# Split the final output tile of the last batch into two column halves across PE, VectorE and the store queue

A Trainium2 kernel in raw Bass, reviewed for correctness before it was run.

## The reference

~~~python
import numpy as np
import jax
import jax.numpy as jnp
def _softmax(x, axis=-1):
    return jax.nn.softmax(x, axis=axis)
def _gelu(x):
    return jax.nn.gelu(x, approximate=True)
def _silu(x):
    return jax.nn.silu(x)
def _sigmoid(x):
    return jax.nn.sigmoid(x)
def _layernorm(x, axis=-1, eps=1e-05):
    m = jnp.mean(x, axis=axis, keepdims=True)
    v = jnp.var(x, axis=axis, keepdims=True)
    return (x - m) / jnp.sqrt(v + eps)
def _scatter_add(tgt, idx, src, axis=0):
    return tgt.at[idx].add(src)
def _segment_sum(src, seg, n):
    return jax.ops.segment_sum(src, seg, n)
kernel_name = 'mk_xattn_seq_d1_seqx_r2_d3dc25'
def setup_inputs(seed: int=0):
    np.random.seed(seed)
    _w = jnp.asarray
    def _rec_inputs():
        import jax
        import jax.numpy as jnp
        _rk = jax.random.key(seed)
        x = -0.0003929 + 0.9999 * jax.random.normal(jax.random.fold_in(_rk, 1), (8, 512, 1024), jnp.float32)
        _lenS = 512 - jax.random.randint(jax.random.fold_in(_rk, 7), (8,), 0, max(1, 512 // 4) + 1, jnp.int32)
        _lenS2 = 512 - jax.random.randint(jax.random.fold_in(_rk, 8), (8,), 0, max(1, 512 // 4) + 1, jnp.int32)
        _ctx_2048P = jax.random.normal(jax.random.fold_in(_rk, 11), (8, 16, 1024), jnp.float32)
        _ctx_2048c = jax.random.dirichlet(jax.random.fold_in(_rk, 511), 0.3 * jnp.ones((16,), jnp.float32), (8, 512))
        _ctx_2048t = jnp.einsum('bsk,bkd->bsd', _ctx_2048c, _ctx_2048P)
        _ctx_2048t = _ctx_2048t * jax.lax.rsqrt(jnp.mean(jnp.square(_ctx_2048t)) + 1e-12) * 0.953939
        ctx_2048 = 2.81802e-05 + 1.00001 * (_ctx_2048t + 0.3 * jax.random.normal(jax.random.fold_in(_rk, 611), (8, 512, 1024), jnp.float32))
        return (x, ctx_2048)
    x, ctx_2048 = _rec_inputs()
    def _L0_xattn_setup():
        import jax, jax.numpy as jnp
        import numpy as np
        B, C1, C2, N = (8, 512, 512, 1024)
        D = C2 // 8
        key = jax.random.key(seed)
        ks = jax.random.split(key, 8)
        s1 = 1.0 / np.sqrt(C1)
        s2 = 1.0 / np.sqrt(C2)
        return {'x1': jax.random.normal(ks[0], (B, C1, N), jnp.float32), 'x2': jax.random.normal(ks[1], (B, C2, N), jnp.float32), 'Wq': jax.random.uniform(ks[2], (D, C1), jnp.float32, -s1, s1), 'bq': jax.random.uniform(ks[3], (D,), jnp.float32, -s1, s1), 'Wk': jax.random.uniform(ks[4], (D, C2), jnp.float32, -s2, s2), 'bk': jax.random.uniform(ks[5], (D,), jnp.float32, -s2, s2), 'Wv': jax.random.uniform(ks[6], (C1, C2), jnp.float32, -s2, s2), 'bv': jax.random.uniform(ks[7], (C1,), jnp.float32, -s2, s2)}
    _L0_xattn_all = _L0_xattn_setup()
    _L0_xattn_in = {k: v for k, v in _L0_xattn_all.items() if k in ('Wq', 'bq', 'Wk', 'bk', 'Wv', 'bv')}
    del _L0_xattn_all
    return {'x': x, 'ctx_2048': ctx_2048, 'L0_xattn_Wq': _L0_xattn_in['Wq'], 'L0_xattn_bq': _L0_xattn_in['bq'], 'L0_xattn_Wk': _L0_xattn_in['Wk'], 'L0_xattn_bk': _L0_xattn_in['bk'], 'L0_xattn_Wv': _L0_xattn_in['Wv'], 'L0_xattn_bv': _L0_xattn_in['bv']}
def reference(x, ctx_2048, L0_xattn_Wq, L0_xattn_bq, L0_xattn_Wk, L0_xattn_bk, L0_xattn_Wv, L0_xattn_bv):
    import jax
    import jax.numpy as jnp
    def _L0_xattn_ref(x1, x2, Wq, bq, Wk, bk, Wv, bv):
        import jax, jax.numpy as jnp
        import numpy as np
        B, C1, C2, N = (8, 512, 512, 1024)
        D = C2 // 8
        q = jnp.einsum('bcn,dc->bnd', x1, Wq) + bq
        k = jnp.einsum('bcn,dc->bdn', x2, Wk) + bk[:, None]
        v = jnp.einsum('bcn,dc->bdn', x2, Wv) + bv[:, None]
        attn = jax.nn.softmax(jnp.einsum('bnd,bdm->bnm', q, k), axis=2)
        attn_out = jnp.einsum('bcm,bnm->bcn', v, attn)
        return attn_out + x1
    x = _L0_xattn_ref(x, ctx_2048, L0_xattn_Wq, L0_xattn_bq, L0_xattn_Wk, L0_xattn_bk, L0_xattn_Wv, L0_xattn_bv)
    return x
_drawn_inputs = setup_inputs
def setup_inputs(seed=0):
    import zlib
    import numpy as np
    out = dict(_drawn_inputs(seed))
    spreads = {}
    factors = {'L0_xattn_bq': 2.746, 'L0_xattn_bk': 8.0}
    for name, (base, spread) in spreads.items():
        noise = np.random.default_rng([zlib.crc32(name.encode()), seed]).standard_normal(out[name].shape)
        drawn = base * np.exp(spread * noise) if base else spread * noise
        out[name] = jnp.asarray(drawn.astype(out[name].dtype))
    for name, factor in factors.items():
        out[name] = (out[name] * factor).astype(out[name].dtype)
    return out
~~~

## The kernel before

This version passed the check below.

~~~python
from contextlib import ExitStack
import concourse.bass as bass
from concourse import mybir
F32 = mybir.dt.float32
F32R = mybir.dt.float32r
ACT = mybir.ActivationFunctionType
ALU = mybir.AluOpType
AX_X = mybir.AxisListType.X
B, C, N, D = 8, 512, 1024, 64
P = 128
KT = C // P
CT = C // P
MT = N // P
HALVES = 2
NH = N // HALVES
NT = NH // P
ST = HALVES * NT
OG = HALVES * CT
ACC = MT + OG
BANKS = 4
OUTS = 4
Q = 32
NQ = P // Q
PAIRS = MT // 2
DVE_PAIRS = PAIRS // 2 + PAIRS
MOVED = NQ * NQ * 16
V_BANK0 = (0, 1, 2, 3, 0, 1, 0, 1)
def build(nc, x1_d, x2_d, wq_d, bq_d, wk_d, bk_d, wv_d, bv_d, out_d):
    with ExitStack() as ctx:
        def sb(name, shape, dt):
            return ctx.enter_context(nc.sbuf_tensor(name, shape, dt))
        def psum(name, shape):
            return ctx.enter_context(nc.psum_tensor(name, shape, F32))
        def sem(name):
            return ctx.enter_context(nc.semaphore(name))
        stage1 = sb("stage1", [P, KT, N], F32)
        stage2 = sb("stage2", [P, KT, N], F32)
        xs_hi = sb("xs_hi", [P, KT, N], F32R)
        xs_lo = sb("xs_lo", [P, KT, N], F32R)
        vt_hi = sb("vt_hi", [P, MT, C], F32R)
        vt_lo = sb("vt_lo", [P, MT, C], F32R)
        probs = sb("probs", [P, 2, N], F32)
        blocks = sb("blocks", [P, N // Q, NT, Q], F32)
        pt_raw = sb("pt_raw", [P, MT, NH], F32)
        pt_hi = sb("pt_hi", [P, MT, NH], F32R)
        pt_lo = sb("pt_lo", [P, MT, NH], F32R)
        q_st = sb("q_st", [P, N], F32R)
        k_hh = sb("k_hh", [P, N], F32R)
        k_ll = sb("k_ll", [P, N], F32R)
        cross = sb("cross", [D, N], F32)
        full = sb("full", [D, N], F32)
        o_sb = sb("o_sb", [P, OUTS, NH], F32)
        wv_hi = sb("wv_hi", [P, KT, C], F32R)
        wv_lo = sb("wv_lo", [P, KT, C], F32R)
        wq_s = sb("wq_s", [P, KT, P], F32R)
        wk_s = sb("wk_s", [P, KT, P], F32R)
        ident = sb("ident", [P, P], F32)
        bias_q = sb("bias_q", [D, 1], F32)
        bias_k = sb("bias_k", [D, 1], F32)
        bias_v = sb("bias_v", [P, CT], F32)
        negmax = sb("negmax", [P, ST], F32)
        rowsum = sb("rowsum", [P, ST], F32)
        inv = sb("inv", [P, ST], F32)
        wv_raw = pt_raw[:, 0:KT, :]
        wq_raw = pt_raw[:, KT, 0:KT * D].rearrange("p (k d) -> p k d", d=D)
        wk_raw = pt_raw[:, KT, KT * D:2 * KT * D].rearrange("p (k d) -> p k d", d=D)
        probs0 = blocks[:].rearrange("p a t r -> p (a t r)").rearrange("p (t n) -> p t n", t=NT)
        probs1 = pt_raw[:].rearrange("p (t a) n -> p t (a n)", t=NT)
        x0_hi = pt_hi[:].rearrange("p (k a) n -> p k (a n)", k=KT)
        x0_lo = pt_lo[:].rearrange("p (k a) n -> p k (a n)", k=KT)
        acc_ps = psum("acc_ps", [P, BANKS, NH])
        s_ps = psum("s_ps", [P, 2, 2, NH])
        s_wk = sem("s_wk")
        s_wq = sem("s_wq")
        s_bk = sem("s_bk")
        s_bqv = sem("s_bqv")
        s_wv = [sem(f"s_wv_{k}") for k in range(KT)]
        s_in1 = [sem(f"s_in1_{k}") for k in range(KT)]
        s_in2 = [sem(f"s_in2_{k}") for k in range(KT)]
        s_res = [sem(f"s_res_{i}") for i in range(OUTS)]
        s_out = [sem(f"s_out_{i}") for i in range(OUTS)]
        s_moved = sem("s_moved")
        s_zero = sem("s_zero")
        s_warm = sem("s_warm")
        s_head = sem("s_head")
        s_headhi = sem("s_headhi")
        s_headlo = sem("s_headlo")
        s_qa = sem("s_qa")
        s_qcross_a = sem("s_qcross_a")
        s_qsum_a = sem("s_qsum_a")
        s_qhi_a = sem("s_qhi_a")
        s_qlo_a = sem("s_qlo_a")
        s_ident = sem("s_ident")
        s_wkhi = sem("s_wkhi")
        s_wklo = sem("s_wklo")
        s_wqhi = sem("s_wqhi")
        s_wqlo = sem("s_wqlo")
        s_wvhi = sem("s_wvhi")
        s_wvlo = sem("s_wvlo")
        s_x1hi = sem("s_x1hi")
        s_x1lo_e = sem("s_x1lo_e")
        s_x1lo_o = sem("s_x1lo_o")
        s_x2hi = sem("s_x2hi")
        s_x2lo_e = sem("s_x2lo_e")
        s_x2lo_o = sem("s_x2lo_o")
        s_q = sem("s_q")
        s_k = sem("s_k")
        s_qcross = sem("s_qcross")
        s_kcross = sem("s_kcross")
        s_qsum = sem("s_qsum")
        s_ksum = sem("s_ksum")
        s_qhi = sem("s_qhi")
        s_qlo = sem("s_qlo")
        s_khi = sem("s_khi")
        s_klo = sem("s_klo")
        s_s = sem("s_s")
        s_max = sem("s_max")
        s_exp = sem("s_exp")
        s_inv = sem("s_inv")
        s_norm = sem("s_norm")
        s_blk = sem("s_blk")
        s_phi = sem("s_phi")
        s_plo = sem("s_plo")
        s_plo_odd = sem("s_plo_odd")
        s_used = sem("s_used")
        s_v = sem("s_v")
        s_vhi = sem("s_vhi")
        s_o = sem("s_o")
        s_acc = sem("s_acc")
        block = ctx.enter_context(nc.Block())
        def first_probs(t):
            return probs0[:, t, :] if t < NT else probs1[:, t - NT, :]
        def t_banks(t):
            return acc_ps[:, 2:4, :] if t < 2 else s_ps[:, t % 2, :, :]
        def turned(t):
            return t_banks(t).rearrange("p a (m r) -> p (a m) r", r=Q)
        def pt_tile(pt, t):
            return pt.rearrange("p m (i t r) -> p t (m i) r", i=NQ, t=NT)[:, t, :, :]
        def half_of(b, h):
            return b * HALVES + h
        @block.sync
        def _(sp):
            def load_x1(b, k):
                sp.dma_start(stage1[:, k, :], x1_d[b, k * P:(k + 1) * P, :]).then_inc(s_in1[k], 16)
            def load_x2(b, k):
                sp.dma_start(stage2[:, k, :], x2_d[b, k * P:(k + 1) * P, :]).then_inc(s_in2[k], 16)
            def residual(b, h, c):
                sp.dma_start(o_sb[:, c, :],
                             x1_d[b, c * P:(c + 1) * P, h * NH:(h + 1) * NH]).then_inc(s_res[c], 16)
            def next_residual(b, h, c):
                sp.wait_ge(s_out[c], half_of(b, h) * 16)
                residual(b, h, c)
            def store(b, h, c):
                sp.wait_ge(s_acc, b * ACC + BANKS + MT + h * CT + c + 1)
                sp.dma_start(out_d[b, c * P:(c + 1) * P, h * NH:(h + 1) * NH],
                             o_sb[:, c, :]).then_inc(s_out[c], 16)
            def move(b, h):
                sp.wait_ge(s_blk, half_of(b, h) * NT + NT)
                for i in range(NQ):
                    src = blocks[i * Q:(i + 1) * Q, :, :, :].rearrange("p (m j) t r -> p j m (t r)", j=NQ)
                    for j in range(NQ):
                        sp.dma_start(pt_raw[j * Q:(j + 1) * Q, :, i * P:(i + 1) * P],
                                     src[:, j, :, :]).then_inc(s_moved, 16)
            def next_x1(b, k):
                sp.wait_ge((s_x1lo_e, s_x1lo_o)[k % 2], b * 2 - 2 + k // 2 + 1)
                load_x1(b, k)
            def next_x2(b, k):
                sp.wait_ge((s_x2lo_e, s_x2lo_o)[k % 2], b * 2 - 2 + k // 2 + 1)
                load_x2(b, k)
            def batch(b, last):
                nb = b + 1
                if not last:
                    for k in range(KT):
                        next_x1(nb, k)
                    for k in (0, 2, 1, 3):
                        next_x2(nb, k)
                move(b, 1)
                store(b, 0, 0)
                store(b, 0, 1)
                next_residual(b, 1, 0)
                for c in (2, 3):
                    store(b, 0, c)
                    next_residual(b, 1, c - 1)
                store(b, 1, 0)
                next_residual(b, 1, 3)
                for c in range(1, CT):
                    store(b, 1, c)
                    if not last:
                        next_residual(nb, 0, c - 1)
                if not last:
                    move(nb, 0)
                    next_residual(nb, 0, CT - 1)
            def weight(k):
                sp.dma_start(wv_raw[:, k, :], wv_d[k * P:(k + 1) * P, :]).then_inc(s_wv[k], 16)
            sp.dma_start(stage2[:, 0, 0:NH], x2_d[0, 0:P, 0:NH]).then_inc(s_head, 16)
            weight(0)
            sp.dma_start(wk_raw, wk_d.rearrange("p (k d) -> p k d", d=D)).then_inc(s_wk, 16)
            sp.dma_start(stage2[:, 0, NH:N], x2_d[0, 0:P, NH:N]).then_inc(s_in2[0], 16)
            for k in range(1, KT):
                load_x2(0, k)
                weight(k)
            load_x1(0, 0)
            sp.dma_start(wq_raw, wq_d.rearrange("p (k d) -> p k d", d=D)).then_inc(s_wq, 16)
            for k in range(1, KT):
                load_x1(0, k)
                if k == 1:
                    sp.dma_start(bias_k[:], bk_d.rearrange("(d a) -> d a", a=1)).then_inc(s_bk, 16)
            sp.dma_start(bias_q[:], bq_d.rearrange("(d a) -> d a", a=1)).then_inc(s_bqv, 16)
            sp.dma_start(bias_v[:], bv_d.rearrange("(p c) -> p c", p=P)).then_inc(s_bqv, 16)
            for c in range(CT):
                residual(0, 0, c)
            with sp.Fori(0, B - 1) as b:
                batch(b, False)
            batch(B - 1, True)
            for i in range(OUTS):
                sp.wait_ge(s_out[i], 16 * B * HALVES)
        @block.gpsimd
        def _(pool):
            def low(out, src, hi):
                return nc.gpsimd.tensor_tensor(out, src, hi.bitcast(F32), ALU.subtract)
            nc.gpsimd.memset(ident[:], 0.0).then_inc(s_zero, 1)
            pool.wait_ge(s_zero, 1)
            nc.gpsimd.affine_select(out=ident[:], in_=ident[:], compare_op=ALU.not_equal, fill=1.0, base=0,
                                    pattern=[[-1, P]], channel_multiplier=1).then_inc(s_ident, 1)
            pool.wait_ge(s_wqhi, 1)
            low(wq_s[:, :, D:2 * D], wq_raw, wq_s[:, :, 0:D]).then_inc(s_wqlo, 1)
            def p_lo(b, j):
                pool.wait_ge(s_phi, half_of(b, 0) * PAIRS + j + 1)
                low(pt_lo[:, 2 * j:2 * j + 2, :], pt_raw[:, 2 * j:2 * j + 2, :],
                    pt_hi[:, 2 * j:2 * j + 2, :]).then_inc(s_plo_odd, 1)
            def x1_lo(b, k):
                pool.wait_ge(s_x1hi, b * KT + k + 1)
                low(xs_lo[:, k, :], stage1[:, k, :], xs_hi[:, k, :]).then_inc((s_x1lo_e, s_x1lo_o)[k % 2], 1)
            def rest(b):
                for i, k in enumerate((0, 2)):
                    pool.wait_ge(s_x2hi, b * KT + i + 1)
                    low(xs_lo[:, k, :], stage2[:, k, :], xs_hi[:, k, :]).then_inc(s_x2lo_e, 1)
                p_lo(b, 1)
                p_lo(b, 3)
            for k in range(KT - 1):
                x1_lo(1, k)
            rest(1)
            with pool.Fori(2, B) as b:
                x1_lo(b, 0)
                x1_lo(b, 2)
                rest(b)
        @block.scalar
        def _(act):
            def copy(out, in_):
                return nc.scalar.activation(out, in_, ACT.Copy)
            def round_x1(b, k):
                act.wait_ge(s_in1[k], b * 16 + 16)
                copy(xs_hi[:, k, :], stage1[:, k, :]).then_inc(s_x1hi, 1)
            def round_x2(b, k):
                act.wait_ge(s_in2[k], b * 16 + 16)
                copy(xs_hi[:, k, :], stage2[:, k, :]).then_inc(s_x2hi, 1)
            def cross_rows(slot):
                return copy(cross[:], s_ps[D:2 * D, slot, :, :].rearrange("p a n -> p (a n)"))
            def q_cross(b):
                act.wait_ge(s_q, b + 1)
                cross_rows(0).then_inc(s_qcross, 1)
            def first_q_cross():
                act.wait_ge(s_ksum, 1)
                act.wait_ge(s_qa, 1)
                copy(cross[:, 0:NH], s_ps[D:2 * D, 1, 0, :]).then_inc(s_qcross_a, 1)
                act.wait_ge(s_q, 1)
                copy(cross[:, NH:N], s_ps[D:2 * D, 1, 1, :]).then_inc(s_qcross, 1)
            def first_q_high_a():
                act.wait_ge(s_qsum_a, 1)
                copy(q_st[0:D, 0:NH], full[:, 0:NH]).then_inc(s_qhi_a, 1)
            def first_q_high_b():
                act.wait_ge(s_qsum, 1)
                copy(q_st[0:D, NH:N], full[:, NH:N]).then_inc(s_qhi, 1)
            def first_k_high(half):
                act.wait_ge(s_ksum, 1)
                copy(k_hh[half * D:(half + 1) * D, :], full[:]).then_inc(s_khi, 1)
            def first_k_lo_copy():
                act.wait_ge(s_klo, 1)
                copy(k_ll[D:2 * D, :], k_ll[0:D, :].bitcast(F32)).then_inc(s_klo, 1)
            def first_k_cross():
                act.wait_ge(s_k, 1)
                cross_rows(0).then_inc(s_kcross, 1)
            def q_high(b):
                act.wait_ge(s_qsum, b + 1)
                copy(q_st[0:D, :], full[:]).then_inc(s_qhi, 1)
            def k_cross(b):
                act.wait_ge(s_k, b + 1)
                cross_rows(1).then_inc(s_kcross, 1)
            def k_high(b):
                act.wait_ge(s_ksum, b + 1)
                for half in range(2):
                    copy(k_hh[half * D:(half + 1) * D, :], full[:]).then_inc(s_khi, 1)
            def first_exp(t):
                act.wait_ge(s_max, t + 1)
                nc.scalar.activation(first_probs(t), s_ps[:, t % 2, :, :].rearrange("p a n -> p (a n)"),
                                     ACT.Exp, bias=negmax[:, t:t + 1],
                                     accum_out=rowsum[:, t:t + 1]).then_inc(s_exp, 1)
            def first_normalise(t):
                act.wait_ge(s_inv, t + 1)
                nc.scalar.activation(first_probs(t), first_probs(t), ACT.Copy,
                                     scale=inv[:, t:t + 1]).then_inc(s_norm, 1)
            def exp(b, t):
                act.wait_ge(s_max, b * ST + t + 1)
                act.wait_ge(s_blk, b * ST + t - 1)
                nc.scalar.activation(probs[:, t % 2, :], s_ps[:, t % 2, :, :].rearrange("p a n -> p (a n)"),
                                     ACT.Exp, bias=negmax[:, t:t + 1],
                                     accum_out=rowsum[:, t:t + 1]).then_inc(s_exp, 1)
            def first_v_hi(m):
                act.wait_ge(s_v, m + 1)
                copy(vt_hi[:, m, :], acc_ps[:, V_BANK0[m], :]).then_inc(s_vhi, 1)
            def v_hi(b, m):
                act.wait_ge(s_v, b * MT + m + 1)
                copy(vt_hi[:, m, :], acc_ps[:, m % BANKS, :]).then_inc(s_vhi, 1)
            def p_hi(b, h, j):
                if j == 0:
                    act.wait_ge(s_moved, half_of(b, h) * MOVED)
                if j < PAIRS - 1:
                    act.wait_ge(s_used, half_of(b, h) * (PAIRS - 1) - (PAIRS - 1) + j + 1)
                else:
                    act.wait_ge(s_o, half_of(b, h) * CT)
                copy(pt_hi[:, 2 * j:2 * j + 2, :], pt_raw[:, 2 * j:2 * j + 2, :]).then_inc(s_phi, 1)
            def v_phase(b):
                v_hi(b, 1)
                exp(b, 4)
                v_hi(b, 2)
                exp(b, 5)
                v_hi(b, 3)
                p_hi(b, 0, 0)
                p_hi(b, 0, 1)
                v_hi(b, 4)
                p_hi(b, 0, 2)
                p_hi(b, 0, 3)
                v_hi(b, 5)
                exp(b, 6)
                v_hi(b, 6)
                v_hi(b, 7)
            def batch(b, last, first=False):
                nb = b + 1
                if first:
                    round_x1(nb, 2)
                    round_x1(nb, 3)
                else:
                    if not last:
                        round_x1(nb, 0)
                        round_x1(nb, 1)
                    exp(b, 7)
                    if not last:
                        round_x1(nb, 2)
                        round_x1(nb, 3)
                if not last:
                    q_cross(nb)
                    round_x2(nb, 0)
                    q_high(nb)
                    round_x2(nb, 2)
                    round_x2(nb, 1)
                    round_x2(nb, 3)
                for j in range(PAIRS):
                    p_hi(b, 1, j)
                if last:
                    return
                k_cross(nb)
                k_high(nb)
                for t in range(NT):
                    exp(nb, t)
                v_hi(nb, 0)
                v_phase(nb)
            def first_p_hi(t):
                act.wait_ge(s_blk, t + 1)
                copy(pt_tile(pt_hi, t), turned(t)).then_inc(s_phi, 1)
            def first_x2_hi(k):
                act.wait_ge(s_in2[k], 16)
                cols = slice(NH if k == 0 else 0, N)
                copy(xs_hi[:, k, cols], stage2[:, k, cols]).then_inc(s_x2hi, 1)
            def weight_hi(k):
                act.wait_ge(s_wv[k], 16)
                copy(wv_hi[:, k, :], wv_raw[:, k, :]).then_inc(s_wvhi, 1)
            def first_x1_hi(k):
                act.wait_ge(s_in1[k], 16)
                copy(x0_hi[:, k, :], stage1[:, k, :]).then_inc(s_x1hi, 1)
            act.wait_ge(s_head, 16)
            copy(xs_hi[:, 0, 0:NH], stage2[:, 0, 0:NH]).then_inc(s_headhi, 1)
            weight_hi(0)
            act.wait_ge(s_wk, 16)
            copy(wk_s[:, :, 0:D], wk_raw).then_inc(s_wkhi, 1)
            first_x2_hi(0)
            for k in range(1, KT):
                first_x2_hi(k)
                weight_hi(k)
            first_x1_hi(0)
            act.wait_ge(s_wq, 16)
            copy(wq_s[:, :, 0:D], wq_raw).then_inc(s_wqhi, 1)
            first_x1_hi(1)
            first_x1_hi(2)
            first_k_cross()
            first_v_hi(0)
            first_x1_hi(3)
            first_k_high(0)
            first_v_hi(1)
            first_k_high(1)
            first_v_hi(2)
            first_q_cross()
            first_q_high_a()
            first_k_lo_copy()
            first_q_high_b()
            first_v_hi(4)
            first_v_hi(3)
            first_exp(0)
            first_exp(1)
            first_v_hi(5)
            first_normalise(1)
            first_p_hi(0)
            first_exp(2)
            first_exp(3)
            first_v_hi(6)
            first_p_hi(1)
            first_p_hi(2)
            first_p_hi(3)
            first_v_hi(7)
            round_x1(1, 0)
            round_x1(1, 1)
            first_exp(4)
            first_exp(5)
            first_normalise(4)
            first_exp(6)
            first_normalise(5)
            first_exp(7)
            first_normalise(6)
            first_normalise(7)
            batch(0, False, first=True)
            with act.Fori(1, B - 1) as b:
                batch(b, False)
            batch(B - 1, True)
        @block.vector
        def _(dve):
            def sub(out, a, hi):
                return nc.vector.tensor_tensor(out, a, hi.bitcast(F32), ALU.subtract)
            def join(bias, slot):
                return nc.vector.scalar_tensor_tensor(
                    out=full[:], in0=s_ps[0:D, slot, :, :].rearrange("p a n -> p (a n)"), scalar=bias[:, 0:1],
                    in1=cross[:], op0=ALU.add, op1=ALU.add)
            def q_sum(b):
                dve.wait_ge(s_qcross, b + 1)
                join(bias_q, 0).then_inc(s_qsum, 1)
            def first_q_sum():
                dve.wait_ge(s_bqv, 2 * 16)
                dve.wait_ge(s_khi, 2)
                dve.wait_ge(s_klo, 1)
                dve.wait_ge(s_qcross_a, 1)
                nc.vector.scalar_tensor_tensor(
                    out=full[:, 0:NH], in0=s_ps[0:D, 1, 0, :], scalar=bias_q[:, 0:1], in1=cross[:, 0:NH],
                    op0=ALU.add, op1=ALU.add).then_inc(s_qsum_a, 1)
                dve.wait_ge(s_qcross, 1)
                nc.vector.scalar_tensor_tensor(
                    out=full[:, NH:N], in0=s_ps[0:D, 1, 1, :], scalar=bias_q[:, 0:1], in1=cross[:, NH:N],
                    op0=ALU.add, op1=ALU.add).then_inc(s_qsum, 1)
            def first_q_low_a():
                dve.wait_ge(s_qhi_a, 1)
                sub(q_st[D:2 * D, 0:NH], full[:, 0:NH], q_st[0:D, 0:NH]).then_inc(s_qlo_a, 1)
            def first_q_low_b():
                dve.wait_ge(s_qhi, 1)
                sub(q_st[D:2 * D, NH:N], full[:, NH:N], q_st[0:D, NH:N]).then_inc(s_qlo, 1)
            def first_k_low():
                dve.wait_ge(s_khi, 1)
                sub(k_ll[0:D, :], full[:], k_hh[0:D, :]).then_inc(s_klo, 1)
            def first_k_sum():
                dve.wait_ge(s_bk, 16)
                dve.wait_ge(s_kcross, 1)
                join(bias_k, 0).then_inc(s_ksum, 1)
            def q_low(b):
                dve.wait_ge(s_qhi, b + 1)
                sub(q_st[D:2 * D, :], full[:], q_st[0:D, :]).then_inc(s_qlo, 1)
            def k_sum(b):
                dve.wait_ge(s_kcross, b + 1)
                join(bias_k, 1).then_inc(s_ksum, 1)
            def k_low(b):
                for half in range(2):
                    dve.wait_ge(s_khi, b * 2 + half + 1)
                    sub(k_ll[half * D:(half + 1) * D, :], full[:], k_hh[0:D, :]).then_inc(s_klo, 1)
            def low_x1(b, k):
                dve.wait_ge(s_x1hi, b * KT + k + 1)
                sub(xs_lo[:, k, :], stage1[:, k, :], xs_hi[:, k, :]).then_inc(s_x1lo_o, 1)
            def low_x2(b, k):
                dve.wait_ge(s_x2hi, b * KT + (1 if k == 0 else 4 if k == 3 else 3))
                sub(xs_lo[:, k, :], stage2[:, k, :], xs_hi[:, k, :]).then_inc((s_x2lo_e, s_x2lo_o)[k % 2], 1)
            def neg_max(b, t):
                dve.wait_ge(s_s, b * ST + t + 1)
                nc.vector.tensor_reduce(negmax[:, t:t + 1], s_ps[:, t % 2, :, :].rearrange("p a n -> p (a n)"),
                                        AX_X, ALU.max, negate=True).then_inc(s_max, 1)
            def inverse(t):
                dve.wait_ge(s_exp, t + 1)
                nc.vector.reciprocal(inv[:, t:t + 1], rowsum[:, t:t + 1]).then_inc(s_inv, 1)
            def normalise(b, t):
                dve.wait_ge(s_exp, b * ST + t + 1)
                nc.vector.reciprocal(inv[:, t:t + 1], rowsum[:, t:t + 1]).then_inc(s_inv, 1)
                dve.wait_ge(s_inv, b * ST + t + 1)
                nc.vector.tensor_scalar(probs[:, t % 2, :], probs[:, t % 2, :], inv[:, t:t + 1], None,
                                        ALU.mult).then_inc(s_norm, 1)
            def first_normalise(t):
                inverse(t)
                dve.wait_ge(s_inv, t + 1)
                nc.vector.tensor_scalar(probs0[:, t, :], probs0[:, t, :], inv[:, t:t + 1], None,
                                        ALU.mult).then_inc(s_norm, 1)
            def first_turn(t):
                dve.wait_ge(s_norm, t + 1)
                nc.vector.transpose(blocks[:, :, t - NT, :],
                                    first_probs(t).rearrange("p (j r) -> p j r", r=Q)).then_inc(s_blk, 1)
            def turn(b, t):
                h, i = t // NT, t % NT
                if i == 0:
                    dve.wait_ge(s_moved, half_of(b, h) * MOVED - MOVED)
                dve.wait_ge(s_norm, b * ST + t + 1)
                nc.vector.transpose(blocks[:, :, i, :],
                                    probs[:, t % 2, :].rearrange("p (j r) -> p j r", r=Q)).then_inc(s_blk, 1)
            def first_v_lo(m):
                dve.wait_ge(s_vhi, {3: 5, 4: 4}.get(m, m + 1))
                sub(vt_lo[:, m, :], acc_ps[:, V_BANK0[m], :], vt_hi[:, m, :]).then_inc(s_acc, 1)
            def v_lo(b, m):
                dve.wait_ge(s_vhi, b * MT + m + 1)
                sub(vt_lo[:, m, :], acc_ps[:, m % BANKS, :], vt_hi[:, m, :]).then_inc(s_acc, 1)
            def p_lo(b, h, j):
                dve.wait_ge(s_phi, half_of(b, h) * PAIRS + j + 1)
                sub(pt_lo[:, 2 * j:2 * j + 2, :], pt_raw[:, 2 * j:2 * j + 2, :],
                    pt_hi[:, 2 * j:2 * j + 2, :]).then_inc(s_plo, 1)
            def out(b, h, c):
                dve.wait_ge(s_o, b * OG + h * CT + c + 1)
                dve.wait_ge(s_res[c], half_of(b, h) * 16 + 16)
                nc.vector.scalar_tensor_tensor(
                    out=o_sb[:, c, :], in0=acc_ps[:, c % BANKS, :], scalar=bias_v[:, c:c + 1],
                    in1=o_sb[:, c, :], op0=ALU.add, op1=ALU.add).then_inc(s_acc, 1)
            def v_phase(b):
                v_lo(b, 1)
                neg_max(b, 4)
                v_lo(b, 2)
                normalise(b, 4)
                neg_max(b, 5)
                v_lo(b, 3)
                normalise(b, 5)
                turn(b, 4)
                p_lo(b, 0, 0)
                v_lo(b, 4)
                neg_max(b, 6)
                p_lo(b, 0, 2)
                turn(b, 5)
                v_lo(b, 5)
                normalise(b, 6)
                v_lo(b, 6)
                neg_max(b, 7)
                turn(b, 6)
                v_lo(b, 7)
                normalise(b, 7)
            def batch(b, last, first=False):
                nb = b + 1
                dve.wait_ge(s_plo_odd, b * 2 + 2)
                if first:
                    first_turn(7)
                else:
                    turn(b, 7)
                if not last:
                    if first:
                        dve.wait_ge(s_x1lo_o, 3)
                    else:
                        low_x1(nb, 1)
                    low_x1(nb, 3)
                out(b, 0, 0)
                out(b, 0, 1)
                if not last:
                    dve.wait_ge(s_klo, nb * 2)
                    q_sum(nb)
                    q_low(nb)
                    low_x2(nb, 1)
                for j in range(PAIRS):
                    p_lo(b, 1, j)
                if not last:
                    low_x2(nb, 3)
                out(b, 0, 2)
                out(b, 0, 3)
                out(b, 1, 0)
                if not last:
                    dve.wait_ge(s_qlo, nb + 1)
                    k_sum(nb)
                    k_low(nb)
                out(b, 1, 1)
                if last:
                    out(b, 1, 2)
                    out(b, 1, 3)
                    return
                neg_max(nb, 0)
                normalise(nb, 0)
                neg_max(nb, 1)
                turn(nb, 0)
                out(b, 1, 2)
                normalise(nb, 1)
                neg_max(nb, 2)
                turn(nb, 1)
                normalise(nb, 2)
                neg_max(nb, 3)
                turn(nb, 2)
                out(b, 1, 3)
                normalise(nb, 3)
                turn(nb, 3)
                v_lo(nb, 0)
                v_phase(nb)
            def first_p_lo(t):
                dve.wait_ge(s_phi, t + 1)
                sub(pt_tile(pt_lo, t), turned(t), pt_tile(pt_hi, t)).then_inc((s_plo, s_plo_odd)[t % 2], 1)
            def first_x2_lo(k):
                dve.wait_ge(s_x2hi, k + 1)
                cols = slice(NH if k == 0 else 0, N)
                sub(xs_lo[:, k, cols], stage2[:, k, cols], xs_hi[:, k, cols]).then_inc(
                    (s_x2lo_e, s_x2lo_o)[k % 2], 1)
            def weight_lo(k):
                dve.wait_ge(s_wvhi, k + 1)
                sub(wv_lo[:, k, :], wv_raw[:, k, :], wv_hi[:, k, :]).then_inc(s_wvlo, 1)
            def first_x1_lo(k):
                dve.wait_ge(s_x1hi, k + 1)
                sub(x0_lo[:, k, :], stage1[:, k, :], x0_hi[:, k, :]).then_inc((s_x1lo_e, s_x1lo_o)[k % 2], 1)
            nc.vector.memset(probs[:, 0, 0:NH], 0.0).then_inc(s_warm, 1)
            nc.vector.memset(negmax[:], 0.0).then_inc(s_acc, BANKS)
            dve.wait_ge(s_headhi, 1)
            sub(xs_lo[:, 0, 0:NH], stage2[:, 0, 0:NH], xs_hi[:, 0, 0:NH]).then_inc(s_headlo, 1)
            weight_lo(0)
            dve.wait_ge(s_wkhi, 1)
            sub(wk_s[:, :, D:2 * D], wk_raw, wk_s[:, :, 0:D]).then_inc(s_wklo, 1)
            first_x2_lo(0)
            for k in range(1, KT):
                first_x2_lo(k)
                weight_lo(k)
            for k in range(KT - 1):
                first_x1_lo(k)
            first_k_sum()
            first_v_lo(0)
            first_x1_lo(3)
            first_v_lo(1)
            first_k_low()
            first_q_sum()
            first_q_low_a()
            first_v_lo(2)
            first_v_lo(4)
            neg_max(0, 0)
            neg_max(0, 1)
            first_v_lo(3)
            first_normalise(0)
            first_q_low_b()
            inverse(1)
            neg_max(0, 2)
            first_v_lo(5)
            neg_max(0, 3)
            first_p_lo(0)
            first_normalise(2)
            first_normalise(3)
            first_v_lo(6)
            first_p_lo(1)
            first_p_lo(2)
            first_p_lo(3)
            first_v_lo(7)
            neg_max(0, 4)
            neg_max(0, 5)
            inverse(4)
            neg_max(0, 6)
            inverse(5)
            first_turn(4)
            neg_max(0, 7)
            first_turn(5)
            inverse(6)
            inverse(7)
            first_turn(6)
            batch(0, False, first=True)
            with dve.Fori(1, B - 1) as b:
                batch(b, False)
            batch(B - 1, True)
        @block.tensor
        def _(pe):
            def project_tile(weights, hi, lo, slot, k, by_rows=False):
                for part, x in enumerate((hi, lo)):
                    for h in range(HALVES):
                        cols = x[:, k, h * NH:(h + 1) * NH]
                        if by_rows:
                            cols = cols.rearrange("p (i t r) -> p t i r", i=NQ, t=NT)
                        mm = nc.tensor.matmul(s_ps[:, slot, h, :], weights[:, k, :], cols,
                                              start=(k == 0 and part == 0), stop=(k == KT - 1 and part == 1))
                return mm
            def scores(t):
                rows = q_st[:, t * P:(t + 1) * P]
                for h in range(HALVES):
                    cols = slice(h * NH, (h + 1) * NH)
                    nc.tensor.matmul(s_ps[:, t % 2, h, :], rows, k_hh[:, cols], start=True, stop=False)
                    mm = nc.tensor.matmul(s_ps[:, t % 2, h, :], rows, k_ll[:, cols], start=False, stop=True)
                mm.then_inc(s_s, 1)
            def scores_first(b, t):
                if t == 0:
                    pe.wait_ge(s_qsum, b + 1)
                    pe.wait_ge(s_qlo, b + 1)
                    pe.wait_ge(s_klo, b * 2 + 2)
                else:
                    pe.wait_ge(s_ksum, b + 1)
                scores(t)
            def scores_next(b, t):
                pe.wait_ge(s_exp, b * ST + t - 1)
                scores(t)
            def v_tile(m, k):
                cols = slice(m * P, (m + 1) * P)
                for x, w in ((xs_hi, wv_hi), (xs_hi, wv_lo), (xs_lo, wv_hi)):
                    mm = nc.tensor.matmul(acc_ps[:, m % BANKS, :], x[:, k, cols], w[:, k, :],
                                          start=(k == 0 and w is wv_hi and x is xs_hi),
                                          stop=(k == KT - 1 and x is xs_lo))
                return mm
            def v_group(b, m, part=None):
                if part != 1:
                    pe.wait_ge(s_acc, b * ACC + m + 1)
                for k in range(KT // 2 if part == 1 else 0, KT // 2 if part == 0 else KT):
                    mm = v_tile(m, k)
                if part != 0:
                    mm.then_inc(s_v, 1)
            def out_part(b, h, c, m):
                if m == 0:
                    pe.wait_ge(s_acc, b * ACC + MT + h * CT + c + 1)
                if c == 0:
                    if h == 0:
                        pe.wait_ge(s_acc, b * ACC + BANKS + m + 1)
                    if m % 2 == 0:
                        j = m // 2
                        if h == 1:
                            pe.wait_ge(s_plo, b * DVE_PAIRS + PAIRS // 2 + j + 1)
                        elif j % 2 == 0:
                            pe.wait_ge(s_plo, b * DVE_PAIRS + j // 2 + 1)
                        else:
                            pe.wait_ge(s_plo_odd, b * 2 + j // 2 + 1)
                cols = slice(c * P, (c + 1) * P)
                for v, p in ((vt_hi, pt_hi), (vt_hi, pt_lo), (vt_lo, pt_hi)):
                    mm = nc.tensor.matmul(acc_ps[:, c % BANKS, :], v[:, m, cols], p[:, m, :],
                                          start=(m == 0 and v is vt_hi and p is pt_hi),
                                          stop=(m == MT - 1 and v is vt_lo))
                if m == MT - 1:
                    mm.then_inc(s_o, 1)
                elif c == CT - 1 and m % 2:
                    mm.then_inc(s_used, 1)
            def q_next(b):
                pe.wait_ge(s_exp, b * ST - 1)
                for k in range(KT):
                    pe.wait_ge((s_x1lo_e, s_x1lo_o)[k % 2], b * 2 + k // 2 + 1)
                    mm = project_tile(wq_s, xs_hi, xs_lo, 0, k, by_rows=True)
                mm.then_inc(s_q, 1)
            def k_next(b):
                pe.wait_ge(s_exp, b * ST)
                for k in range(KT):
                    pe.wait_ge((s_x2lo_e, s_x2lo_o)[k % 2], b * 2 + k // 2 + 1)
                    mm = project_tile(wk_s, xs_hi, xs_lo, 1, k)
                mm.then_inc(s_k, 1)
            def v_phase(b):
                for m in range(1, MT):
                    v_group(b, m)
                    if m in (1, 2, 4, 5):
                        scores_next(b, NT + (1, 2, 4, 5).index(m))
            def batch(b, last, first=False):
                nb = b + 1
                for c in range(CT):
                    for m in range(MT):
                        if first and (c, m) == (0, 1):
                            scores(5)
                        if first and (c, m) == (0, 3):
                            scores_next(0, 6)
                        if first and (c, m) == (0, 5):
                            scores_next(0, 7)
                        if (c, m) == (2, 0) and not last:
                            q_next(nb)
                        out_part(b, 0, c, m)
                for c in range(CT):
                    for m in range(MT):
                        if not last:
                            if (c, m) == (1, 0):
                                k_next(nb)
                            if (c, m) == (2, 3):
                                scores_first(nb, 0)
                            if (c, m) == (2, 6):
                                scores_first(nb, 1)
                            if (c, m) == (3, 1):
                                scores_next(nb, 2)
                            if (c, m) == (3, 5):
                                scores_next(nb, 3)
                        out_part(b, 1, c, m)
                if last:
                    return
                v_group(nb, 0)
                v_phase(nb)
            def first_turn(t):
                pe.wait_ge(s_norm, t + 1)
                if t == 0:
                    pe.wait_ge(s_acc, BANKS + 5)
                elif t == 1:
                    pe.wait_ge(s_plo, 1)
                for m in range(MT):
                    mm = nc.tensor.transpose(t_banks(t)[:, m // NT, (m % NT) * P:(m % NT + 1) * P],
                                             probs0[:, t, m * P:(m + 1) * P], ident[:])
                mm.then_inc(s_blk, 1)
            def first_k(k, part):
                for h in range(HALVES):
                    mm = nc.tensor.matmul(s_ps[:, 0, h, :], wk_s[:, k, :],
                                          (xs_hi, xs_lo)[part][:, k, h * NH:(h + 1) * NH],
                                          start=(k == 0 and part == 0), stop=(k == KT - 1 and part == 1))
                return mm
            def first_v_term(k, x, w):
                for m in range(BANKS):
                    nc.tensor.matmul(acc_ps[:, m, :], x[:, k, m * P:(m + 1) * P], w[:, k, :],
                                     start=(k == 0 and x is xs_hi and w is wv_hi), stop=False)
            def first_v_last(m):
                k = KT - 1
                for x, w in ((xs_hi, wv_hi), (xs_lo, wv_hi), (xs_hi, wv_lo)):
                    mm = nc.tensor.matmul(acc_ps[:, m, :], x[:, k, m * P:(m + 1) * P], w[:, k, :],
                                          start=False, stop=(w is wv_lo))
                mm.then_inc(s_v, 1)
            def first_v_group(m, part=None):
                if part != 1:
                    pe.wait_ge(s_acc, BANKS + (1, 2, 4, 6)[m - 4])
                for k in range(KT // 2 if part == 1 else 0, KT // 2 if part == 0 else KT):
                    for x, w in ((xs_hi, wv_hi), (xs_hi, wv_lo), (xs_lo, wv_hi)):
                        mm = nc.tensor.matmul(acc_ps[:, V_BANK0[m], :], x[:, k, m * P:(m + 1) * P], w[:, k, :],
                                              start=(k == 0 and x is xs_hi and w is wv_hi),
                                              stop=(k == KT - 1 and x is xs_lo))
                if part != 0:
                    mm.then_inc(s_v, 1)
            def first_q(k):
                pe.wait_ge((s_x1lo_e, s_x1lo_o)[k % 2], k // 2 + 1)
                for h in range(HALVES):
                    for part, x in enumerate((x0_hi, x0_lo)):
                        cols = x[:, k, h * NH:(h + 1) * NH].rearrange("p (i t r) -> p t i r", i=NQ, t=NT)
                        mm = nc.tensor.matmul(s_ps[:, 1, h, :], wq_s[:, k, :], cols,
                                              start=(k == 0 and part == 0), stop=(k == KT - 1 and part == 1))
                    if k == KT - 1:
                        mm.then_inc((s_qa, s_q)[h], 1)
            pe.wait_ge(s_warm, 1)
            for i in range(2):
                nc.tensor.matmul(s_ps[:, 1, i, :], probs[:, 0, 0:P], probs[:, 0, 0:NH], start=True, stop=True)
            pe.wait_ge(s_acc, BANKS)
            pe.wait_ge(s_headhi, 1)
            pe.wait_ge(s_wvhi, 1)
            first_v_term(0, xs_hi, wv_hi)
            pe.wait_ge(s_headlo, 1)
            first_v_term(0, xs_lo, wv_hi)
            pe.wait_ge(s_wvlo, 1)
            first_v_term(0, xs_hi, wv_lo)
            pe.wait_ge(s_wklo, 1)
            pe.wait_ge(s_x2hi, 1)
            first_k(0, 0)
            pe.wait_ge(s_x2lo_e, 1)
            first_k(0, 1)
            for k in (1, 2):
                pe.wait_ge(s_x2hi, k + 1)
                first_k(k, 0)
                pe.wait_ge(s_wvhi, k + 1)
                first_v_term(k, xs_hi, wv_hi)
                pe.wait_ge((s_x2lo_e, s_x2lo_o)[k % 2], k // 2 + 1)
                first_k(k, 1)
                first_v_term(k, xs_lo, wv_hi)
                pe.wait_ge(s_wvlo, k + 1)
                first_v_term(k, xs_hi, wv_lo)
            pe.wait_ge(s_x2hi, KT)
            first_k(KT - 1, 0)
            pe.wait_ge(s_x2lo_o, 2)
            first_k(KT - 1, 1).then_inc(s_k, 1)
            pe.wait_ge(s_wvlo, KT)
            for m in range(BANKS):
                first_v_last(m)
            pe.wait_ge(s_wqlo, 1)
            first_q(0)
            first_q(1)
            first_q(2)
            first_q(3)
            first_v_group(4)
            first_v_group(5, part=0)
            pe.wait_ge(s_klo, 2)
            pe.wait_ge(s_qlo_a, 1)
            scores(0)
            pe.wait_ge(s_qsum, 1)
            scores(1)
            first_v_group(5, part=1)
            scores_next(0, 2)
            first_v_group(6, part=0)
            pe.wait_ge(s_ident, 1)
            first_turn(0)
            scores_next(0, 3)
            first_v_group(6, part=1)
            first_v_group(7, part=0)
            first_turn(1)
            first_turn(2)
            first_turn(3)
            first_v_group(7, part=1)
            pe.wait_ge(s_qlo, 1)
            pe.wait_ge(s_plo, 2)
            scores(4)
            pe.wait_ge(s_plo_odd, 2)
            batch(0, False, first=True)
            with pe.Fori(1, B - 1) as b:
                batch(b, False)
            batch(B - 1, True)
_INS = ["x", "ctx_2048", "L0_xattn_Wq", "L0_xattn_bq", "L0_xattn_Wk", "L0_xattn_bk", "L0_xattn_Wv", "L0_xattn_bv"]
def kernel(**inputs):
    import numpy as _np
    import concourse.bacc as _bacc
    from concourse import mybir as _mybir
    from concourse.bass_utils import run_bass_kernel_spmd as _run
    nc = _bacc.Bacc("TRN2", target_bir_lowering=False, num_devices=1, dynamic_dma_scratch_size=2048)
    arrays, args = {}, []
    for name in _INS:
        a = _np.asarray(inputs[name])
        if a.ndim == 2:
            a = a.T
        if name in ("L0_xattn_Wq", "L0_xattn_Wk"):
            a = a.reshape(KT, P, D).transpose(1, 0, 2).reshape(P, KT * D)
        if name == "L0_xattn_bv":
            a = a.reshape(CT, P).T.reshape(C)
        a = _np.ascontiguousarray(a)
        arrays[f"in_{name}_dram"] = a
        args.append(nc.dram_tensor(f"in_{name}_dram", a.shape, _mybir.dt.from_np(a.dtype), kind="ExternalInput").ap())
    out = nc.dram_tensor("out_dram", (B, C, N), F32, kind="ExternalOutput").ap()
    build(nc, *args, out)
    r = _run(nc, [arrays], core_ids=[0])
    return r.results[0]["out_dram"]
~~~

## The change

The change shortens the tail of the kernel. The last output tile (batch 7, second row half, last channel tile) is computed as two 256-column halves, each with its own complete accumulation over the eight key tiles. VectorE can then add bias and residual to the first half, and the sync queue can store it, while TensorE still computes the second half. The semaphore counts on `s_o`, `s_acc` and `s_out[3]` each grow by one step to cover the extra piece.

~~~diff
--- before.py
+++ after.py
@@ -183,9 +183,16 @@
                     next_residual(b, 1, c - 1)
                 store(b, 1, 0)
                 next_residual(b, 1, 3)
                 for c in range(1, CT):
-                    store(b, 1, c)
+                    if last and c == CT - 1:
+                        for part in range(2):
+                            cols = slice(part * NH // 2, (part + 1) * NH // 2)
+                            sp.wait_ge(s_acc, b * ACC + BANKS + MT + CT + c + part + 1)
+                            sp.dma_start(out_d[b, c * P:(c + 1) * P, NH + cols.start:NH + cols.stop],
+                                         o_sb[:, c, cols]).then_inc(s_out[c], 16)
+                    else:
+                        store(b, 1, c)
                     if not last:
                         next_residual(nb, 0, c - 1)
                 if not last:
                     move(nb, 0)
@@ -212,9 +219,9 @@
             with sp.Fori(0, B - 1) as b:
                 batch(b, False)
             batch(B - 1, True)
             for i in range(OUTS):
-                sp.wait_ge(s_out[i], 16 * B * HALVES)
+                sp.wait_ge(s_out[i], 16 * B * HALVES + (16 if i == OUTS - 1 else 0))
         @block.gpsimd
         def _(pool):
             def low(out, src, hi):
                 return nc.gpsimd.tensor_tensor(out, src, hi.bitcast(F32), ALU.subtract)
@@ -526,8 +533,16 @@
                 dve.wait_ge(s_res[c], half_of(b, h) * 16 + 16)
                 nc.vector.scalar_tensor_tensor(
                     out=o_sb[:, c, :], in0=acc_ps[:, c % BANKS, :], scalar=bias_v[:, c:c + 1],
                     in1=o_sb[:, c, :], op0=ALU.add, op1=ALU.add).then_inc(s_acc, 1)
+            def last_out(b, part):
+                c = CT - 1
+                cols = slice(part * NH // 2, (part + 1) * NH // 2)
+                dve.wait_ge(s_o, b * OG + CT + c + part + 1)
+                dve.wait_ge(s_res[c], half_of(b, 1) * 16 + 16)
+                nc.vector.scalar_tensor_tensor(
+                    out=o_sb[:, c, cols], in0=acc_ps[:, c % BANKS, cols], scalar=bias_v[:, c:c + 1],
+                    in1=o_sb[:, c, cols], op0=ALU.add, op1=ALU.add).then_inc(s_acc, 1)
             def v_phase(b):
                 v_lo(b, 1)
                 neg_max(b, 4)
                 v_lo(b, 2)
@@ -581,9 +596,10 @@
                     k_low(nb)
                 out(b, 1, 1)
                 if last:
                     out(b, 1, 2)
-                    out(b, 1, 3)
+                    last_out(b, 0)
+                    last_out(b, 1)
                     return
                 neg_max(nb, 0)
                 normalise(nb, 0)
                 neg_max(nb, 1)
@@ -733,8 +749,20 @@
                 if m == MT - 1:
                     mm.then_inc(s_o, 1)
                 elif c == CT - 1 and m % 2:
                     mm.then_inc(s_used, 1)
+            def last_out_part(b):
+                c = CT - 1
+                pe.wait_ge(s_acc, b * ACC + MT + CT + c + 1)
+                for part in range(2):
+                    cols = slice(part * NH // 2, (part + 1) * NH // 2)
+                    for m in range(MT):
+                        for v, p in ((vt_hi, pt_hi), (vt_hi, pt_lo), (vt_lo, pt_hi)):
+                            mm = nc.tensor.matmul(acc_ps[:, c % BANKS, cols], v[:, m, c * P:(c + 1) * P],
+                                                  p[:, m, cols],
+                                                  start=(m == 0 and v is vt_hi and p is pt_hi),
+                                                  stop=(m == MT - 1 and v is vt_lo))
+                    mm.then_inc(s_o, 1)
             def q_next(b):
                 pe.wait_ge(s_exp, b * ST - 1)
                 for k in range(KT):
                     pe.wait_ge((s_x1lo_e, s_x1lo_o)[k % 2], b * 2 + k // 2 + 1)
@@ -776,10 +804,12 @@
                             if (c, m) == (3, 1):
                                 scores_next(nb, 2)
                             if (c, m) == (3, 5):
                                 scores_next(nb, 3)
-                        out_part(b, 1, c, m)
+                        if not last or c < CT - 1:
+                            out_part(b, 1, c, m)
                 if last:
+                    last_out_part(b)
                     return
                 v_group(nb, 0)
                 v_phase(nb)
             def first_turn(t):
~~~

## The check

The check is the build for the chip, then a run in the instruction-level simulator with its race detector on. The run must end, and the outputs must be finite and agree with the reference within bounds. The ways it can end:

A. it passes
B. a data race: two accesses to the same memory (SBUF, PSUM or DRAM) that nothing orders, a PSUM bank conflict among them
C. a semaphore race: a wait that different increments can meet, or an increment or clear that is not ordered with a wait and can change what the wait sees
D. deadlock or hang: instructions wait on each other for ever, whether the build finds the cycle, the simulator stops, or the run times out
E. NaN or inf turns up in an output or on the way
F. wrong values: finite, but they differ from the reference by more than the check allows
G. a read of memory that was never written or still holds another tile's data, or an access out of bounds
H. the build refuses the kernel: no space, an operand or instruction that the hardware rules do not allow, or a check of the builder such as low-precision accumulation
I. the chip stops the program with an error

## The review, before the run

**PSUM bank 3 in the tail (least trusted).** `acc_ps` is `[P, BANKS, NH]` in fp32, so each `acc_ps[:, c, :]` is exactly one 2 KiB bank. `last_out_part` writes both halves to `acc_ps[:, c % BANKS, cols]` with c = 3. Part 0 takes columns 0–255 and part 1 takes columns 256–511 of the same bank, on all 128 partitions.

The last matmul of part 0 does `mm.then_inc(s_o, 1)`, which brings `s_o` to 64. PE then goes straight into the 24 matmuls of part 1. The only wait in the function, `pe.wait_ge(s_acc, b * ACC + MT + CT + c + 1)`, stands before the `part` loop.

VectorE's `last_out(b, 0)` waits for `s_o >= 7*8+4+3+0+1 = 64`. It then reads `acc_ps[:, 3, 0:256]`. Nothing orders that read against part 1's writes, and making the two overlap is the purpose of the split.

The columns are disjoint, but the Trainium skill's PSUM page says a collision goes by bank and 32-partition quadrant. It reports a TensorE write against a VectorE access as an error even when the columns differ. All four quadrants are shared here.

The earlier code avoids this. `first_q` also splits by half, but its halves are `s_ps[:, 1, 0, :]` and `s_ps[:, 1, 1, :]`, which are two banks. Elsewhere `out_part` returns to a bank only after a wait proves that its previous reader finished. No such line covers part 1.

**Written bits.** Part 1's first matmul has `start=True`, which clears the bits of the whole bank but not its data. Part 0 has already issued its last accumulating matmul, so no sum is lost. Values should be right if the overlap is ignored.

**Entry to bank 3.** The PE wait is `7*16+8+4+3+1 = 128`. `s_acc` reaches 4+112+8+4 = 128 at `out(7, 0, 3)`, the previous reader of bank 3. Safe.

**`s_o`.** Seven earlier groups of batch 7 bring it to 63, and the halves give 64 and 65. `last_out` waits for 64 and 65. The largest other wait is VectorE's 63 in `out(7, 1, 2)`, and ACT's largest is `half_of(b, h) * CT` = 60. Safe.

**`s_acc`.** `out(7, 1, 2)` brings it to 131, and the halves give 132 and 133. The store waits are `112+4+8+4+3+part+1` = 132 and 133. Only VectorE increments it. Safe.

**`s_out[3]`.** There are fifteen whole stores plus two halves, so 17 × 16 = 272, and the final wait is 256 + 16. Both half stores share the semaphore, but no wait comes between them and 272 needs both in full. The last residual's wait for 240 comes before them. Safe.

**`s_used`.** `last_out_part` drops the three increments of half 15. The largest wait in `p_hi` is `15*3-3+2+1 = 45`, which halves 0–14 supply. Safe.

**Operands of the last tile.** The `s_plo` waits for half 1 stand at c = 0 in `out_part`, which still runs. All of `pt_hi`, `pt_lo`, `vt_hi` and `vt_lo` is therefore ready by c = 3. Nothing rewrites them in the last batch.

**`o_sb`.** The residual is guarded by `s_res[3] >= 256`. The store of columns 0–255 may run beside VectorE's write of 256–511, but those bytes are disjoint, and SBUF has no bank rule like PSUM's. Safe.

**Shapes and numerics.** Slices are 0:256 and 256:512, and the output columns are 512:768 and 768:1024. Each column sums the same 24 terms in the same order as before. The loop guard `if not last or c < CT - 1` skips exactly the replaced tile. No deadlock: PE's part 1 waits on nobody.

The open question is whether the race detector tracks PSUM by bank or by exact bytes. Given the hardware rule and the certain overlap, a bank conflict is the likely report.

A 0.19, B 0.73, C 0.02, D 0.01, E 0.01, F 0.01, G 0.01, H 0.01, I 0.01

Forecast: B

## The result

The version failed with a data race.

~~~text
PsumBankConflict: PSUM bank conflict (core 0): DVE READ(acc_ps) and the earlier PE WRITE(acc_ps) both use PSUM bank 3, partitions 0-31, and nothing orders them: the earlier instruction is PE instruction #2870 and engine DVE is only synchronized with PE instructions through #2850. Two engines may not access one 2048-byte PSUM bank within the same 32-partition quadrant at the same time, reads included and whether or not their bytes overlap (here partitions 0-127 on PE and 0-127 on DVE): the bank is one single-ported RAM per partition and the hardware does not arbitrate. On trn2 the NEFF runs to completion and NRT reports TRAINIUM_NC_ERROR_TYPE_PSUM_COLLISION (NRT_EXEC_COMPLETED_WITH_ERR, code 1004), a colliding read can return corrupted data and a colliding Activation or DVE write is mostly dropped; measured for every pairing of a PE write, an Activation read or write and a DVE read or write in one block, clean across quadrants and across banks. Order the two with a semaphore wait, or put them on different banks. (neuron-cc's scheduler fences such pairs, in a pass concourse does not run; Tile serializes the accesses to each PSUM bank.)
Prior Instruction I-2609 :  PE Matmult out=[dt.float32@acc_ps_set+1792:[[2048, 128], [1, 256]]] in=[dt.float32r@pt_lo_set+3328:[[4096, 128], [1, 256]], dt.float32r@vt_hi_set+3456:[[4096, 128], [1, 128]]] start_tensor_calc=False stop_tensor_calc=False tile_size=(128, 128) tile_position=(0, 0) 
Current Instruction I-1223 : DVE TensorScalarPtr wait:S[s_res_3]>=256 out=[dt.float32@o_sb_set+1536:[[2048, 128], [1, 256]]] in=[dt.float32@acc_ps_set+1536:[[2048, 128], [1, 256]], dt.float32@bias_v_set+3:[[4, 128], [1, 1]], dt.float32@o_sb_set+1536:[[2048, 128], [1, 256]]] op0=AluOpType.add reverse0=False op1=AluOpType.add reverse1=False apply_transpose=False is_tensor_scalar_addr=False is_scalar_tensor_tensor=True is_tensor_tensor_scan=False negate_second_output=False  update:S[s_acc]++1
~~~

## The repair

A later version passed the same check. Against the failing version:

~~~diff
--- before.py
+++ after.py
@@ -136,6 +136,8 @@
             return t_banks(t).rearrange("p a (m r) -> p (a m) r", r=Q)
         def pt_tile(pt, t):
             return pt.rearrange("p m (i t r) -> p t (m i) r", i=NQ, t=NT)[:, t, :, :]
+        def last_bank(part):
+            return acc_ps[:, CT - 1, 0:NH // 2] if part == 0 else s_ps[:, 0, 0, 0:NH // 2]
         def half_of(b, h):
             return b * HALVES + h
         @block.sync
@@ -540,7 +542,7 @@
                 dve.wait_ge(s_o, b * OG + CT + c + part + 1)
                 dve.wait_ge(s_res[c], half_of(b, 1) * 16 + 16)
                 nc.vector.scalar_tensor_tensor(
-                    out=o_sb[:, c, cols], in0=acc_ps[:, c % BANKS, cols], scalar=bias_v[:, c:c + 1],
+                    out=o_sb[:, c, cols], in0=last_bank(part), scalar=bias_v[:, c:c + 1],
                     in1=o_sb[:, c, cols], op0=ALU.add, op1=ALU.add).then_inc(s_acc, 1)
             def v_phase(b):
                 v_lo(b, 1)
@@ -757,7 +759,7 @@
                     cols = slice(part * NH // 2, (part + 1) * NH // 2)
                     for m in range(MT):
                         for v, p in ((vt_hi, pt_hi), (vt_hi, pt_lo), (vt_lo, pt_hi)):
-                            mm = nc.tensor.matmul(acc_ps[:, c % BANKS, cols], v[:, m, c * P:(c + 1) * P],
+                            mm = nc.tensor.matmul(last_bank(part), v[:, m, c * P:(c + 1) * P],
                                                   p[:, m, cols],
                                                   start=(m == 0 and v is vt_hi and p is pt_hi),
                                                   stop=(m == MT - 1 and v is vt_lo))
~~~

## Which parts matter

Each of these was run through the same check:

- only the part of the repair at lines 139 to 139 (from `def half_of(b, h):`) of the failing version: failed with a data race, as before
- the repair without its part at lines 543 to 543 (from `out=o_sb[:, c, cols], in0=acc_ps[:, c % BANKS, cols], scalar=bias_v[:,`) of the failing version: gave wrong values ("output 0 (8, 512, 1024): relative error 4.990e-02 (under 2e-2 is asked for); farthest at (7, 416, 958): 2.381369113922119 for -1.1789578199386597")
- the repair without its part at lines 760 to 760 (from `mm = nc.tensor.matmul(acc_ps[:, c % BANKS, cols], v[:, m, c * P:(c + 1`) of the failing version: failed with a data race, as before

## Why

**The fault.** The two column halves of the last tile share one PSUM bank, and the engines are allowed to work on them at once. The lines are `mm = nc.tensor.matmul(acc_ps[:, c % BANKS, cols], v[:, m, c * P:(c + 1) * P],` on PE and `in0=acc_ps[:, c % BANKS, cols]` on VectorE. With c = 3, both halves lie in the single 2048-byte bank 3.

**The order of events.**
- The last matmul of part 0 raises `s_o` to 64, which is all that `last_out(7, 0)` needs from PE.
- The only wait in `last_out_part` stands before the `part` loop, so PE goes straight on to write columns 256–511 of bank 3.
- VectorE then reads columns 0–255 of the same bank on the same partitions. The bytes differ, but the bank and the quadrants are the same.

**The message fits this count.**
- The DVE input `acc_ps_set+1536` is 3 × 512, the start of bank 3, with 256 columns. This is part 0's read.
- The PE output `acc_ps_set+1792` is 256 columns further on, so it belongs to part 1.
- The PE inputs `pt_lo_set+3328` (6 × 512 + 256) and `vt_hi_set+3456` (6 × 512 + 384) give m = 6, c = 3 and the middle of the three terms. That is matmul 6 × 3 + 2 = 20 of part 1.
- The message places the write at `#2870` and DVE's knowledge of PE at `#2850`, a distance of 20. If each matmul is one instruction, `#2850` is the last matmul of part 0, the one that raises `s_o`.

**The repair.** `last_bank` leaves part 0 in bank 3 and sends part 1 to `s_ps[:, 0, 0, 0:NH // 2]`, which is another bank. The run without the matmul edit still failed with a data race, so moving PE's write is what removes the conflict.

The run without the VectorE edit gave wrong values instead. There PE wrote part 1 into `s_ps`, while VectorE still took columns 256–511 from bank 3. The farthest error, (7, 416, 958), lies in the region of that quarter: channels 384–511, columns 768–1023. By the code, those PSUM columns were last written by `out_part` for half 0, c = 3, so a stale sum is the likely value; the run does not print where it came from. That edit therefore keeps the reader with its data and has no part in the race. The helper alone changes nothing.

**The borrowed bank is free.** Its last users are the scores of t = 6 in batch 7 and their readers, `neg_max(7, 6)` and `exp(7, 6)`. PE's `s_plo` waits for half 1 sit at c = 0. They lead back through `p_lo`, `p_hi`, `move(7, 1)` (`s_blk` ≥ 64), `turn(7, 7)` and `normalise(7, 7)` (`s_exp` ≥ 64), so both readers have finished. In the last batch `q_next`, `k_next` and the next batch's scores are skipped, so nothing else writes there. This is a cure: the overlap stays, on two banks, and the whole repair passed.

The changes to the stores, to the counts of `s_o`, `s_acc` and `s_out`, and to the loop guard are not the fault, and the repair leaves them untouched; the `s_o` step after part 0 matters here in that it releases VectorE while PE goes on. A wait before part 1 for `last_out(7, 0)` should also order the pair, but would give up the overlap (not run). The evidence does not settle how much time the split saves.

## On a chip

Yes, harm is to be expected on a chip. The Trainium skill's PSUM page, PSUM — Partial Sum Buffer, and the tool message both say that overlapping accesses by two engines to one bank and quadrant are not arbitrated: the run ends with status 1004 and a colliding read can return wrong data, even at disjoint columns. Whether every run would overlap depends on timing that no chip run above shows, though PE enters part 1 without a wait just as VectorE is released.

## The review in hindsight

The review was right, and for the cause that the tool reported. The deciding step was to turn the column split into banks: "Part 0 takes columns 0–255 and part 1 takes columns 256–511 of the same bank, on all 128 partitions." It then found that the function's only wait "stands before the `part` loop", with `s_o` = 64 as the value that releases VectorE.

The comparison with `first_q`, whose halves lie in two banks, pointed at the kind of change that later repaired the kernel. The counts it closed (`s_o` 64 and 65, `s_acc` 132 and 133, `s_out[3]` 272) agree with the repaired version, which keeps them and passes.

It left open whether the race detector works by bank or by bytes. The message answers that it works by bank and 32-partition quadrant: "whether or not their bytes overlap".

## What to carry to other kernels

When an output tile is split so that one engine can drain the first piece while TensorE computes the next, check that the pieces lie in different PSUM banks or different 32-partition quadrants. Disjoint columns of one bank are not enough, and neither are correct semaphore counts for each piece. When a piece moves to another bank, move the matmul output and the reader together and show that the bank's earlier users have finished and that nothing else uses it meanwhile: moving only the writer gave wrong values here, and moving only the reader left the race.
